# A change to a kernel

A Trainium2 kernel in raw Bass. Each change is traced through the code before it is run; then its result is given, and at the end why.

## The inputs

From the reference program:

~~~python
kernel_name = 'mk_seq_postln_d1_jaxref_r8_d8bcbc'
_drawn_inputs = setup_inputs
def setup_inputs(seed: int=0):
    np.random.seed(seed)
    _w = jnp.asarray
    def _L0_attn_setup():
        import jax, jax.numpy as jnp
        import numpy as np
        NUM_HEADS = 16
        key = jax.random.key(seed)
        ks = jax.random.split(key, 5)
        B, S, D = (2, 256, 128)
        q = jax.random.normal(ks[0], (B, S, D), dtype=jnp.float32)
        k = jax.random.normal(ks[1], (B, S, D), dtype=jnp.float32)
        v = jax.random.normal(ks[2], (B, S, D), dtype=jnp.float32)
        in_w = jax.random.normal(ks[3], (3 * D, D), dtype=jnp.float32) * 0.02
        qkv_bias = jnp.zeros((3 * D,), dtype=jnp.float32)
        out_w = jax.random.normal(ks[4], (D, D), dtype=jnp.float32) * 0.02
        out_b = jnp.zeros((D,), dtype=jnp.float32)
        return {'q': q, 'k': k, 'v': v, 'in_w': in_w, 'qkv_bias': qkv_bias, 'out_w': out_w, 'out_b': out_b}
    _L0_attn_in = _L0_attn_setup()
    def _L0_ffn_setup():
        import jax, jax.numpy as jnp
        import numpy as np
        DIM = 128
        HIDDEN = 384
        SCALE = 1.0 / 127.0
        def _dequant(w_int, dtype):
            return w_int.astype(dtype) * jnp.asarray(SCALE, dtype)
        key = jax.random.key(seed)
        k_x, k_g, k_u, k_d = jax.random.split(key, 4)
        x = jax.random.normal(k_x, (4, 256, DIM), dtype=jnp.float32)
        w_gate = jax.random.randint(k_g, (HIDDEN, DIM), -127, 128, dtype=jnp.int32)
        w_up = jax.random.randint(k_u, (HIDDEN, DIM), -127, 128, dtype=jnp.int32)
        w_down = jax.random.randint(k_d, (DIM, HIDDEN), -127, 128, dtype=jnp.int32)
        return {'x': x, 'w_gate': w_gate, 'w_up': w_up, 'w_down': w_down}
    _L0_ffn_in = _L0_ffn_setup()
    _d = {'L0_attn_q': _L0_attn_in['q'], 'L0_attn_k': _L0_attn_in['k'], 'L0_attn_v': _L0_attn_in['v'], 'L0_attn_in_w': _L0_attn_in['in_w'], 'L0_attn_qkv_bias': _L0_attn_in['qkv_bias'], 'L0_attn_out_w': _L0_attn_in['out_w'], 'L0_attn_out_b': _L0_attn_in['out_b'], 'L0_ffn_w_gate': _L0_ffn_in['w_gate'], 'L0_ffn_w_up': _L0_ffn_in['w_up'], 'L0_ffn_w_down': _L0_ffn_in['w_down']}
    _x0 = _d['L0_attn_q']
    _d['L0_attn_q'] = jax.random.normal(jax.random.fold_in(jax.random.key(seed), 1), (8, 512, 128), dtype=_x0.dtype)
    del _x0
    return _d
def setup_inputs(seed=0):
    import zlib
    import numpy as np
    out = dict(_drawn_inputs(seed))
    spreads = {'L0_attn_qkv_bias': (0.0, 0.1), 'L0_attn_out_b': (0.0, 0.1)}
    factors = {'L0_attn_in_w': 8.0}
    for name, (base, spread) in spreads.items():
        noise = np.random.default_rng([zlib.crc32(name.encode()), seed]).standard_normal(out[name].shape)
        drawn = base * np.exp(spread * noise) if base else spread * noise
        out[name] = jnp.asarray(drawn.astype(out[name].dtype))
    for name, factor in factors.items():
        out[name] = (out[name] * factor).astype(out[name].dtype)
    return out
~~~

## The kernel

This version passes the check below. Parts that the changes do not touch are left out, as marked.

~~~python
from contextlib import ExitStack
import numpy as np
import concourse.bass as bass
from concourse import mybir
ALU = mybir.AluOpType
ACT = mybir.ActivationFunctionType
AX = mybir.AxisListType
F32 = mybir.dt.float32
BF16 = mybir.dt.bfloat16
I32 = mybir.dt.int32
P = 128
H = 16
HD = 8
G = 4
J = H // G
NT = 4
EPS = 1e-5
WEIGHT_SCALE = 1.0 / 127.0
PRODUCTS = 6
ROWS = HD * PRODUCTS
SHIFT_ROW = 96
SCORE_ROWS = 96
BANKS = 3
OROWS = 32
TWO_ONES = float(np.uint32(0x3F803F80).view(np.float32))
def transformer_layer(nc, x, in_w, qkv_bias, out_w, out_b, w_gate, w_up, w_down, out):
    B, S, D = x.shape
    HID = w_gate.shape[0]
    C = HID // P
    assert D == P and S == NT * P and HID == C * P and D == H * HD
    SCALING = float(HD) ** 0.5
    q_scratch = nc.dram_tensor("q_scratch", (B, P, PRODUCTS, S), BF16, kind="Internal").ap()
    k_scratch = nc.dram_tensor("k_scratch", (B, P, PRODUCTS, S), BF16, kind="Internal").ap()
    o_scratch = nc.dram_tensor("o_scratch", (B, H, OROWS, S), F32, kind="Internal").ap()
    r_scratch = nc.dram_tensor("r_scratch", (B, H, S), F32, kind="Internal").ap()
# ... lines 36 to 39 left out
    with ExitStack() as ctx:
        def sb(name, shape, dt=F32):
            return ctx.enter_context(nc.sbuf_tensor(name, shape, dt))
        def psum(name, shape):
            return ctx.enter_context(nc.psum_tensor(name, shape, F32))
        def sem(name):
            return ctx.enter_context(nc.semaphore(name))
# ... lines 47 to 86 left out
        y2 = sb("y2", [P, NT, P])
        norm1, norm2 = ([sb(f"{name}{k}", [P, NT, *width]) for name, width in
                         (("stats", (6,)), ("mean_var", (2,)), ("var_eps", ()), ("rstd", ()))] for k in (1, 2))
# ... lines 90 to 98 left out
        ps_b = psum("ps_b", [P, BANKS, S])
        ps_a = psum("ps_a", [P, BANKS, S])
        ps_o = psum("ps_o", [P, S])
        ps_m = psum("ps_m", [P, S])
# ... lines 103 to 166 left out
        hidden_done = sem("hidden_done")
        down_made = sem("down_made")
        y2_made = sem("y2_made")
        y2_stats = sem("y2_stats")
        y2_mv = sem("y2_mv")
        var2_ready = sem("var2_ready")
        rstd2_ready = sem("rstd2_ready")
        result_made = sem("result_made")
        result_stored = sem("result_stored")
        LAST = B - 1
        EARLY = 2 * 16 - G * NT // 2
        def whole(i):
            known = isinstance(i, int)
            rest = not known or i >= 2
            post = not known or i >= 1
            v_ahead = not known or 1 <= i <= LAST - 1
            proj = not known or 1 <= i <= LAST - 2
            return rest, post, v_ahead, proj
        def since(tile, before):
            if tile >= BANKS or before == 0:
                return BANKS
            return min(n for n in range(tile + 1, tile + before + 1) if (before + tile - n) % BANKS == tile % BANKS)
        def exists(i, unit_ahead):
            return not isinstance(i, int) or G * i + unit_ahead < G * B
        def tiles_of(i, slot, j):
            if is_first(i):
                extra = (slot + 1) // 2
                first = EARLY + 4 * slot + j + extra
                count = 2 if j == J - 1 and slot % 2 == 0 else 1
                return [(a // 16, a // 4 % 4, a % 4, a) for a in range(first, first + count)]
            ahead = slot // NT + 2
            return [(ahead, slot % NT, j, 4 * slot + j)] if exists(i, ahead) else []
        CATCH_UP_TURNS = (2, 6, 9, 13)
        def is_first(i):
            return isinstance(i, int) and i == 0
        def is_last(i):
            return isinstance(i, int) and i == LAST
        UP_BANKS = (2, 0, 1)
        def rows(half):
            return (2 * half, 2 * half + 1), slice(2 * half * P, 2 * (half + 1) * P)
        def rounds(eng, batch_round):
            batch_round(0)
            batch_round(1)
            with eng.Fori(2, B - 2) as i:
                batch_round(i)
            batch_round(B - 2)
            batch_round(B - 1)
        block = ctx.enter_context(nc.Block())
        @block.sync
        def _(sp):
# ... lines 217 to 222 left out
            def load_x(n):
                sp.wait_ge(xT_made, n)
                sp.dma_start(x_in[:, :, :], x_rows[n]).then_inc(x_loaded, 16)
            def store_q(n):
                groups = ((5, 6), (3, 5), (0, 3)) if isinstance(n, int) else ((0, 3), (3, 5), (5, 6))
                for c, end in groups:
                    if not isinstance(n, int):
                        if c == 0:
                            sp.wait_ge(q_chain, 3 * n + 3)
                    elif c == 5:
                        sp.wait_ge(q_kept, 2 * n + 2)
                    else:
                        sp.wait_ge(q_chain, 3 * n + end - c)
                    sp.dma_start(q_scratch[n, :, c:end, :], q_parts[:, 0:end - c, :]).then_inc(q_stored, 16)
            def store_k(n):
                for part, c, end in ((0, 0, 3), (1, 3, 5), (2, 5, 6)):
                    if not isinstance(n, int):
                        if part == 0:
                            sp.wait_ge(k_chain, 3 * n + 3)
                    elif part == 0:
                        sp.wait_ge(k_kept, 2 * n + 2)
                    else:
                        sp.wait_ge(k_chain, 3 * n + 1 + part)
                    sp.dma_start(k_scratch[n, :, c:end, :],
                                 k_parts[:, part:part + 1, :].to_broadcast([P, end - c, S])).then_inc(k_stored, 16)
            def fill_stacks(i, ahead):
                n, g = i + ahead // G, ahead % G
                if g == 0 or isinstance(i, int):
                    sp.wait_ge(q_stored, 48 * n + 48)
                sp.dma_start(q_stack[0:ROWS, g, :, :], q_stacks[n, g]).then_inc(stack_filled[g], 16)
                if g == 0 or isinstance(i, int):
                    sp.wait_ge(k_stored, 48 * n + 48)
                sp.dma_start(k_stack[0:ROWS, g, :, :], k_stacks[n, g]).then_inc(stack_filled[g], 16)
            def fill_shift(i, ahead):
                g = ahead % G
                sp.wait_ge(shift_split, 2 * (G * i + ahead) + 2)
                for c in range(2):
                    row = q_stack[SHIFT_ROW + c:SHIFT_ROW + c + 1, g, :, :].rearrange("o j s -> o (j s)")
                    sp.dma_start(row, shift_parts[:, c, :]).then_inc(shift_filled[g], 16)
            def store_o(i, behind):
                g = G - behind
                sp.wait_ge(o_kept, G * i + g + 1)
                sp.dma_start(o_scratch[i, J * g:J * g + J].rearrange("j r s -> (j r) s"), o_raw[:, g % 2, :]
                             ).then_inc(o_stored[g % 2], 16)
# ... lines 267 to 279 left out
            def reload_x(n):
                if not isinstance(n, int) or n >= 1:
                    sp.wait_ge(x_bias_added, n)
                sp.dma_start(x_again[:, :, :], x_rows[n]).then_inc(x_reloaded, 16)
            def store_result(n):
                sp.wait_ge(result_made, n + 1)
                sp.dma_start(out_rows[n], result[:, :, :]).then_inc(result_stored, 16)
# ... lines 287 to 300 left out
            def batch_round(i):
                rest, post, v_ahead, proj = whole(i)
                for g in range(G):
# ... lines 304 to 309 left out
                    if g > 0:
                        if not (isinstance(i, int) and i == LAST):
                            store_o(i, G - g + 1)
                    elif post:
                        store_o(i - 1, 1)
                    if exists(i, g + 1) and not is_first(i):
# ... lines 316 to 331 left out
            for half in range(2):
                ts = slice(2 * half, 2 * half + 2)
                sp.wait_ge(result_made, LAST + half + 1)
                sp.dma_start(out_rows[LAST, :, ts, :], result[:, ts, :]).then_inc(result_stored, 16)
            sp.wait_ge(result_stored, 16 * (B + 1))
        @block.tensor
        def _(pe):
            pe.wait_ge(ident_made, 1)
            def keep_warm(count, bank):
                for _ in range(count):
                    pe.matmul(bank[:, 0:P], ident[:, :], ident[:, :], start=True, stop=True)
            def turn_ffn_weights():
                for w in range(3):
                    pe.wait_ge(w_scaled, w + 1)
                    if w == 0:
                        pe.wait_ge(w_ready, 2)
                    for c in range(C):
                        last = pe.transpose(ps_b[:, w, c * P:(c + 1) * P], w_deq[:, w, c, :], ident[:, :])
                    last.then_inc(w_transposed, 1)
            def turn_x(n, bank=ps_m):
                pe.wait_ge(x_loaded, 16 * n + 16)
                for t in range(NT):
                    last = pe.transpose(bank[:, t * P:(t + 1) * P], x_in[:, t, :], ident[:, :])
                last.then_inc(xT_made, 1)
            def project_q(n, bank):
                pe.wait_ge(xT_kept, n + 1)
                pe.matmul(bank, wT[:, 0, :], xT[:, :], start=True, stop=True).then_inc(q_made, 1)
            def project_k(n, bank):
                pe.matmul(bank, wT[:, 1, :], xT[:, :], start=True, stop=True).then_inc(k_made, 1)
            def project_v(bank):
                for t in range(NT):
                    last = pe.matmul(bank[:, t * P:(t + 1) * P], xT[:, t * P:(t + 1) * P], wT[:, 2, :],
                                     start=True, stop=True)
                last.then_inc(v_made, 1)
            def score_a(i, ahead, t, j, tile, before):
                g = ahead % G
                a = 16 * (G * i + ahead) + 4 * t + j
                free = a - since(tile, before) + 1
                if not isinstance(free, int) or free > 0:
                    pe.wait_ge(a_reduced, free)
                pe.matmul(ps_a[:, tile % BANKS, :], q_stack[0:SCORE_ROWS, g, j, t * P:(t + 1) * P],
                          k_stack[0:SCORE_ROWS, g, j, :], start=True, stop=True).then_inc(a_scored, 1)
            def wait_stack(i, ahead):
                pe.wait_ge(stack_filled[ahead % G], 32 * (i + ahead // G) + 32)
            def score_b(i, g, t, j):
                tile = 4 * (NT * g + t) + j
                free = 64 * i + tile - since(tile, 64) + 1
                if not isinstance(free, int) or free > 0:
                    pe.wait_ge(exp_done, free)
                pe.matmul(ps_b[:, tile % BANKS, :], k_stack[:, g, j, t * P:(t + 1) * P], q_stack[:, g, j, :],
                          start=True, stop=True).then_inc(b_scored, 1)
            def weigh_values(i, slot):
                g, t = slot // NT, slot % NT
                pe.wait_ge(exp_done, 4 * (16 * i + slot) + 4)
                if t == 0:
                    pe.wait_ge(v_filled, G * i + g + 1)
                    if not is_first(i):
                        if exists(i, g + 1):
                            split_of(i, g + 1)
                        else:
                            pe.wait_ge(o_kept, G * i + g)
                    elif g >= 1:
                        pe.wait_ge(o_kept, g)
                    else:
                        pe.wait_ge(q_kept, 6)
                for j in range(J):
                    last = pe.matmul(ps_o[OROWS * j:OROWS * j + OROWS, :], v_ones[:, g, t, j, :],
                                     probs[:, t % 2, j, :], start=(t == 0), stop=(t == NT - 1))
                last.then_inc(pv_done, 1)
            def turn_shift(i, ahead, bank):
                pe.wait_ge(a_reduced, 16 * (G * i + ahead) + 16)
                pe.transpose(bank[0:J * NT, 0:P], neg_max[:, ahead % 2, :], ident[:, :]).then_inc(shift_turned, 1)
            def project_out(ts, bank):
                for t in ts:
                    last = pe.matmul(bank[:, t * P:(t + 1) * P], oT_norm[:, t * P:(t + 1) * P], wT[:, 3, :],
                                     start=True, stop=True)
                last.then_inc(out_made, 1)
            def turn_x1(ts, bank):
                for t in ts:
                    last = pe.transpose(bank[:, t * P:(t + 1) * P], x1[:, t, :], ident[:, :])
                last.then_inc(x1T_made, 1)
            def gate(c, cols, bank):
                pe.matmul(bank[:, cols], gateT[:, c * P:(c + 1) * P], x1T[:, cols], start=True, stop=True
                          ).then_inc(gate_made, 1)
            def up(c, cols, bank):
                pe.matmul(bank[:, cols], upT[:, c * P:(c + 1) * P], x1T[:, cols], start=True, stop=True
                          ).then_inc(up_made, 1)
            def turn_outputs(g):
                pe.wait_ge(o_kept, G * LAST + g + 1)
                pe.wait_ge(a_reduced, 16 * G * B)
                if g >= 2:
                    pe.wait_ge(hidden_done, C * (LAST - 1) + UP_BANKS.index(g % BANKS) + 1)
                for t in range(NT):
                    last = pe.transpose(ps_a[:, g % BANKS, t * P:(t + 1) * P], o_raw[:, g % 2, t * P:(t + 1) * P],
                                        ident[:, :])
                last.then_inc(o_turned, 1)
            def down(half, bank):
                for t in (2 * half, 2 * half + 1):
                    for c in range(C):
                        last = pe.matmul(bank[:, t * P:(t + 1) * P], hidden[:, c, t * P:(t + 1) * P],
                                         downT[:, c, :], start=(c == 0), stop=(c == C - 1))
                last.then_inc(down_made, 1)
            turn_x(0)
            pe.wait_ge(w_loaded, 16)
            for c in range(2):
                last = pe.transpose(ps_b[:, 0, c * P:(c + 1) * P], in_w_sb[:, c, :], ident[:, :])
            last.then_inc(w_transposed, 1)
            pe.wait_ge(out_w_loaded, 16)
            pe.transpose(ps_b[:, 1, 0:P], in_w_sb[:, 2, :], ident[:, :])
            pe.transpose(ps_b[:, 1, P:2 * P], out_w_sb[:, :], ident[:, :]).then_inc(w_transposed, 1)
            pe.wait_ge(w_ready, 1)
            project_q(0, ps_a[:, 0, :])
            project_k(0, ps_a[:, 1, :])
            turn_x(1)
            pe.wait_ge(w_ready, 2)
            project_v(ps_a[:, 2, :])
            turn_ffn_weights()
            project_q(1, ps_o[:, :])
            project_k(1, ps_m[:, :])
            pe.wait_ge(w_ready, 5)
            project_v(ps_b[:, 0, :])
            pe.wait_ge(v_kept, 1)
            for a in range(EARLY):
                if a == 4:
                    turn_x(2, ps_b[:, 1, :])
                if a == 8:
                    pe.wait_ge(q_kept, 4)
                    project_q(2, ps_o[:, :])
                if a == 12:
# ... lines 461 to 465 left out
                if a == 16:
                    turn_shift(0, 0, ps_b[:, 2, :])
            pe.wait_ge(v_kept, 2)
            pe.wait_ge(xT_kept, 3)
            def split_of(i, ahead):
                pe.wait_ge(shift_split, 2 * (G * i + ahead) + 2)
            def misc(i, slot):
# ... lines 473 to 480 left out
                if slot == 1 and rest:
                    if v_ahead:
                        pe.wait_ge(v_kept, i + 2)
                    else:
                        up_taken(i - 2, C - 1)
                    pe.wait_ge(hidden_done, C * (i - 2) + C)
                    down(0, ps_m)
                if slot == 2 and rest:
                    pe.wait_ge(y2_made, 2 * (i - 2) + 1)
                    down(1, ps_m)
                if slot == 3 and proj:
                    if rest:
                        pe.wait_ge(y2_made, 2 * (i - 1))
                    else:
                        pe.wait_ge(v_kept, i + 2)
# ... lines 496 to 498 left out
                if slot == 5 and post:
                    if proj:
                        pe.wait_ge(q_kept, 2 * (i + 2) + 2)
                    else:
                        pe.wait_ge(y2_made, 2 * (i - 1))
                    pe.wait_ge(o_normed, i)
                    project_out(range(NT), ps_m)
                if slot == 6 and proj:
                    if post:
                        pe.wait_ge(y1_made, i)
                    else:
                        split_of(i, 2)
                    project_k(i + 2, ps_m[:, :])
                whole_bank = slice(0, S)
                if slot == 8 and post:
                    if proj:
                        pe.wait_ge(k_kept, 2 * (i + 2) + 2)
                    pe.wait_ge(x1_made, i)
                    turn_x1(range(NT), ps_m)
                if is_last(i):
                    c = (slot - 9) // 2
                    if slot in (9, 11, 13):
                        if c == 0:
                            pe.wait_ge(x1T_kept, i)
                        else:
                            pe.wait_ge(gated_done, C * n + c)
                        gate(c, whole_bank, ps_m)
                    if slot in (10, 12, 14):
                        if c == 0:
                            pe.wait_ge(a_reduced, 16 * G * B)
                        else:
                            pe.wait_ge(o_rows_made, c)
                        up(c, whole_bank, ps_a[:, UP_BANKS[c], :])
                    if slot in (8, 9, 13):
                        turn_outputs((8, 9, 13).index(slot))
                    return
                if slot == 9 and post:
                    pe.wait_ge(x1T_kept, i)
                    gate(0, whole_bank, ps_m)
                if slot == 10 and post:
                    pe.wait_ge(gated_done, C * n + 1)
                    up(0, whole_bank, ps_m)
                if slot == 12 and post:
                    up_taken(n, 0)
                    gate(1, whole_bank, ps_m)
                if slot == 13 and post:
                    pe.wait_ge(gated_done, C * n + 2)
                    up(1, whole_bank, ps_m)
                if slot == 14 and post:
                    up_taken(n, 1)
                    gate(2, whole_bank, ps_m)
                if slot == 15 and post:
                    pe.wait_ge(gated_done, C * n + 3)
                    up(2, whole_bank, ps_m)
            def up_taken(n, c):
                pe.wait_ge(up_kept, C * n + c + 1)
            def batch_round(i):
                before = {0: 0, 1: 6 * 16}.get(i, 64) if isinstance(i, int) else 64
                for slot in range(G * NT):
                    g, t = slot // NT, slot % NT
                    if t == 0:
                        pe.wait_ge(shift_filled[g], 32 * i + 32)
                    for j in range(J):
                        for ahead, query, head, tile in tiles_of(i, slot, j):
                            if query == 0 and head == 0:
                                wait_stack(i, ahead)
                            score_a(i, ahead, query, head, tile, before)
                        score_b(i, g, t, j)
                        if j == 1:
                            if slot > 0:
                                weigh_values(i, slot - 1)
                            elif not isinstance(i, int) or i > 0:
                                weigh_values(i - 1, G * NT - 1)
                            if is_first(i) and slot in CATCH_UP_TURNS:
                                ahead = CATCH_UP_TURNS.index(slot) + 1
                                split_of(i, ahead - 1)
                                if ahead == 1:
                                    pe.wait_ge(k_kept, 6)
                                turn_shift(i, ahead, ps_m)
                    if t == 0 and not is_first(i) and exists(i, g + 1):
                        pe.wait_ge(o_kept, G * i + g)
                        turn_shift(i, g + 1, ps_o)
                    misc(i, slot)
            rounds(pe, batch_round)
            weigh_values(LAST, G * NT - 1)
            turn_outputs(G - 1)
            keep_warm(4, ps_b[:, 0, :])
            pe.wait_ge(o_rows_made, G)
            pe.wait_ge(hidden_done, C * LAST)
            for half, bank in enumerate((ps_o, ps_a[:, 1, :])):
                for t in rows(half)[0]:
                    last = pe.transpose(bank[:, t * P:(t + 1) * P], o_rows[:, t, :], ident[:, :])
                last.then_inc(o_rows_turned, 1)
            keep_warm(3, ps_b[:, 0, :])
            for half, bank in enumerate((ps_a[:, 2, :], ps_m)):
                pe.wait_ge(o_rows_kept, half + 1)
                project_out(rows(half)[0], bank)
            for half in range(2):
                down(half, ps_a[:, half, :])
            for half, bank in enumerate((ps_o, ps_m)):
                pe.wait_ge(x1_made, LAST + half + 1)
                turn_x1(rows(half)[0], bank)
                if half == 0:
                    keep_warm(2, ps_b[:, 0, :])
            for half in range(2):
                cols = rows(half)[1]
                pe.wait_ge(x1T_kept, LAST + half + 1)
                for c in range(C):
                    if half:
                        pe.wait_ge(gated_done, C * LAST + c + 1)
                    gate(c, cols, ps_b[:, c, :])
                    if half:
                        pe.wait_ge(hidden_done, C * LAST + c + 1)
                    elif c == 0:
                        pe.wait_ge(y2_made, 2 * LAST)
                    up(c, cols, ps_a[:, c, :])
            for half, bank in enumerate((ps_o, ps_m)):
                pe.wait_ge(hidden_done, C * (LAST + half) + C)
                down(half, bank)
        @block.scalar
        def _(act):
            with nc.allow_non_contiguous_dma(reason="a bias per partition, 384 numbers once"):
                act.dma_start(bias_col[:, :], qkv_bias.rearrange("(c p) -> p c", p=P)).then_inc(bias_loaded, 16)
            bias_2d = qkv_bias.rearrange("(a n) -> a n", a=1)
            act.dma_start(v_bias[:, :], bias_2d[:, 2 * P:3 * P].to_broadcast([P, P])).then_inc(bias_loaded, 16)
            act.dma_start(o_bias[:, :], out_b.rearrange("(a n) -> a n", a=1).to_broadcast([P, P])
                          ).then_inc(bias_loaded, 16)
            def keep_weights(w, dst, src):
                act.wait_ge(w_transposed, w + 1)
                act.copy(dst, src).then_inc(w_ready, 1)
            def keep_xT(n, bank=ps_m[:, :]):
                act.wait_ge(xT_made, n + 1)
                if not isinstance(n, int) or n >= 1:
                    act.wait_ge(v_made, n)
                act.copy(xT[:, :], bank).then_inc(xT_kept, 1)
            def keep_q(n, bank):
                act.wait_ge(q_made, n + 1)
                if not isinstance(n, int) or n >= 1:
                    act.wait_ge(q_stored, 48 * n)
                act.activation(q_full[:, :], bank, ACT.Identity, bias=bias_q[:, :], scale=1.0 / SCALING
                               ).then_inc(q_kept, 1)
                act.activation(q_parts[:, 0, :], bank, ACT.Identity, bias=bias_q[:, :], scale=1.0 / SCALING
                               ).then_inc(q_kept, 1)
            def keep_k(n, bank):
                act.wait_ge(k_made, n + 1)
                if not isinstance(n, int) or n >= 1:
                    act.wait_ge(k_stored, 48 * n)
                act.activation(k_full[:, :], bank, ACT.Identity, bias=bias_col[:, 1:2]).then_inc(k_kept, 1)
                act.activation(k_parts[:, 0, :], bank, ACT.Identity, bias=bias_col[:, 1:2]
                               ).then_inc(k_kept, 1)
            def keep_v(n, bank):
                act.wait_ge(v_made, n + 1)
                if not isinstance(n, int) or n >= 1:
                    act.wait_ge(v_filled, G * n)
                act.copy(v_rows[:, :, :].rearrange("p t n -> p (t n)"), bank).then_inc(v_kept, 1)
            def exponentials(i, slot, j):
                s = 16 * i + slot
                act.wait_ge(b_scored, 4 * s + j + 1)
                if j == 0 and (not isinstance(s, int) or s >= 2):
                    act.wait_ge(pv_done, s - 1)
                act.activation(probs[:, slot % 2, j, :], ps_b[:, (4 * slot + j) % BANKS, :], ACT.Exp
                               ).then_inc(exp_done, 1)
            def keep_o(i, g):
                act.wait_ge(pv_done, NT * (G * i + g) + NT)
                if isinstance(i, int) and i == LAST and g >= 2:
                    act.wait_ge(o_turned, g - 1)
                elif not isinstance(i, int) or G * i + g >= 2:
                    act.wait_ge(o_stored[g % 2], 16 * (2 * i + g // 2))
                act.copy(o_raw[:, g % 2, :], ps_o[:, :]).then_inc(o_kept, 1)
            def keep_x1T(n):
                act.wait_ge(x1T_made, n + 1)
                act.copy(x1T[:, :], ps_m[:, :]).then_inc(x1T_kept, 1)
            def gate_tanh(n, c):
                act.wait_ge(gate_made, C * n + c + 1)
                if not isinstance(n, int) or C * n + c >= 1:
                    act.wait_ge(gated_done, C * n + c)
                act.activation(tanh[:, :], ps_m[:, :], ACT.Tanh, scale=0.5).then_inc(tanh_done, 1)
            def keep_up(n, c):
                act.wait_ge(up_made, C * n + c + 1)
                if not isinstance(n, int) or C * n + c >= 1:
                    act.wait_ge(hidden_done, C * n + c)
                act.copy(up_rows[:, :], ps_m[:, :]).then_inc(up_kept, 1)
            keep_xT(0)
            keep_weights(0, wT[:, 0:2, :].rearrange("p c n -> p (c n)"), ps_b[:, 0, 0:2 * P])
            act.wait_ge(bias_loaded, 48)
            act.mul(bias_q[:, :], bias_col[:, 0:1], 1.0 / SCALING).then_inc(bias_q_made, 1)
            keep_weights(1, wT[:, 2:4, :].rearrange("p c n -> p (c n)"), ps_b[:, 1, 0:2 * P])
            act.wait_ge(bias_q_made, 1)
            keep_q(0, ps_a[:, 0, :])
            keep_k(0, ps_a[:, 1, :])
            keep_v(0, ps_a[:, 2, :])
            keep_xT(1)
            keep_weights(2, gateT[:, :], ps_b[:, 0, 0:C * P])
            keep_weights(3, upT[:, :], ps_b[:, 1, 0:C * P])
            keep_weights(4, downT[:, :, :].rearrange("p c n -> p (c n)"), ps_b[:, 2, 0:C * P])
            keep_q(1, ps_o[:, :])
            keep_v(1, ps_b[:, 0, :])
            keep_k(1, ps_m[:, :])
            keep_xT(2, ps_b[:, 1, :])
            keep_q(2, ps_o[:, :])
            keep_k(2, ps_m[:, :])
            def batch_round(i):
                rest, post, v_ahead, proj = whole(i)
                for slot in range(G * NT):
# ... lines 703 to 722 left out
                    if t == 0 and g > 0:
                        keep_o(i, g - 1)
                    elif t == 0 and (not isinstance(i, int) or i > 0):
                        keep_o(i - 1, G - 1)
                    exponentials(i, slot, 2)
                    exponentials(i, slot, 3)
            rounds(act, batch_round)
            keep_o(LAST, G - 1)
            for half, bank in enumerate((ps_o, ps_a[:, 1, :])):
                cols = rows(half)[1]
                act.wait_ge(o_rows_turned, half + 1)
                act.wait_ge(out_made, LAST)
                act.copy(oT_norm[:, cols], bank[:, cols]).then_inc(o_rows_kept, 1)
            for half, bank in enumerate((ps_o, ps_m)):
                cols = rows(half)[1]
                act.wait_ge(x1T_made, LAST + half + 1)
                act.copy(x1T[:, cols], bank[:, cols]).then_inc(x1T_kept, 1)
            for half in range(2):
                cols = rows(half)[1]
                for c in range(C):
                    act.wait_ge(gate_made, C * (LAST + half) + c + 1)
                    act.activation(probs[:, 0, c, cols], ps_b[:, c, cols], ACT.Tanh, scale=0.5
                                   ).then_inc(tanh_done, 1)
        @block.vector
        def _(dve):
# ... lines 748 to 750 left out
            def split_parts(n, full, rest, parts, kept, chain):
                dve.wait_ge(kept, 2 * n + 2)
                dve.tensor_tensor(rest[:, :], full[:, :], parts[:, 0, :], ALU.subtract).then_inc(chain, 1)
                dve.wait_ge(chain, 3 * n + 1)
                dve.tensor_copy(parts[:, 1, :], rest[:, :]).then_inc(chain, 1)
                dve.wait_ge(chain, 3 * n + 2)
                dve.tensor_tensor(parts[:, 2, :], rest[:, :], parts[:, 1, :], ALU.subtract).then_inc(chain, 1)
            def maxima(i, ahead, t, j, tile):
                a = 16 * (G * i + ahead) + 4 * t + j
                dve.wait_ge(a_scored, a + 1)
                dve.tensor_reduce(neg_max[:, ahead % 2, NT * j + t:NT * j + t + 1], ps_a[:, tile % BANKS, :],
                                  AX.X, ALU.max, negate=True).then_inc(a_reduced, 1)
            def split_shift(i, ahead, bank):
# ... lines 764 to 773 left out
            def reciprocals(n):
                dve.wait_ge(o_loaded, 32 * n + 32)
                if not isinstance(n, int) or n >= 1:
                    dve.wait_ge(recip_stored, 16 * n)
                dve.reciprocal(recips[:, :], sums[:, :]).then_inc(recip_done, 1)
            def moments(y, norm, ts, done):
                for t in ts:
                    last = dve.bn_stats(norm[0][:, t, :], y[:, t, :])
                last.then_inc(done, 1)
            def aggregate(norm, ts, aggregated):
                for t in ts:
                    last = dve.bn_aggr(norm[1][:, t, :], norm[0][:, t, :])
                last.then_inc(aggregated, 1)
            def normalize(dst, y, norm, ts, done):
                for t in ts:
                    last = dve.tensor_scalar(dst[:, t, :], y[:, t, :], norm[1][:, t, 0:1], norm[3][:, t:t + 1],
                                             ALU.subtract, ALU.mult)
                last.then_inc(done, 1)
            def residual_1(ts, bank):
                dve.tensor_tensor(y1[:, ts[0]:ts[-1] + 1, :], bank.rearrange("p (t n) -> p t n", n=P),
                                  x_biased[:, ts[0]:ts[-1] + 1, :], ALU.add).then_inc(y1_made, 1)
            def gate_product(n, c, t, bank, out):
                dve.wait_ge(tanh_done, C * n + c + 1)
                if not isinstance(n, int) or C * n + c >= 1:
                    dve.wait_ge(hidden_done, C * n + c)
                dve.scalar_tensor_tensor(out=out, in0=t, scalar=1.0, in1=bank, op0=ALU.add, op1=ALU.mult
                                         ).then_inc(gated_done, 1)
            def residual_2(n, half, bank):
                dve.wait_ge(down_made, 2 * n + half + 1)
                ts = slice(2 * half, 2 * half + 2)
                dve.tensor_tensor(y2[:, ts, :], bank[:, 2 * half * P:2 * (half + 1) * P]
                                  .rearrange("p (t n) -> p t n", t=2), x1[:, ts, :], ALU.add
                                  ).then_inc(y2_made, 1)
            def finish_rows(n):
                dve.wait_ge(rstd2_ready, n + 1)
                if not isinstance(n, int) or n >= 1:
                    dve.wait_ge(result_stored, 16 * n)
                normalize(result, y2, norm2, range(NT), result_made)
            def gate_and_up(n, c):
                dve.wait_ge(up_made, C * n + c + 1)
                dve.wait_ge(gated_done, C * n + c + 1)
                dve.wait_ge(down_made, 2 * n)
                dve.tensor_tensor(hidden[:, c, :], gated[:, :], ps_a[:, UP_BANKS[c], :], ALU.mult).then_inc(hidden_done, 1)
            def finish_heads(g):
                dve.wait_ge(o_turned, g + 1)
                turned = ps_a[:, g % BANKS, :].rearrange("p (t j r) -> p t j r", t=NT, j=J)
                dve.reciprocal(recip_cols[:, g, :, :], turned[:, :, :, HD]).then_inc(recip_cols_made, 1)
                dve.wait_ge(recip_cols_made, g + 1)
                dve.tensor_tensor(o_rows[:, :, g * J * HD:(g + 1) * J * HD].rearrange("p t (j d) -> p t j d", j=J),
                                  turned[:, :, :, 0:HD],
                                  recip_cols[:, g, :, :].rearrange("p t (j o) -> p t j o", o=1)
                                  .to_broadcast([P, NT, J, HD]), ALU.mult).then_inc(o_rows_made, 1)
# ... lines 826 to 831 left out
            for a in range(EARLY):
                maxima(0, a // 16, a // 4 % 4, a % 4, a)
                if a == 16:
                    split_shift(0, 0, ps_b[:, 2, :])
            def batch_round(i):
                rest, post, v_ahead, proj = whole(i)
                for slot in range(G * NT):
                    g, t = slot // NT, slot % NT
                    def take(j):
                        for ahead, query, head, tile in tiles_of(i, slot, j):
                            maxima(i, ahead, query, head, tile)
                    if slot in (2, 3) and rest:
                        residual_2(i - 2, slot - 2, ps_m)
                    if slot in (4, 5) and rest:
                        if slot == 4:
                            dve.wait_ge(y2_made, 2 * (i - 1))
                        moments(y2, norm2, rows(slot - 4)[0], y2_stats)
                    if slot == 6 and post:
                        dve.wait_ge(out_made, i)
# ... lines 851 to 859 left out
                    if slot == 9 and rest:
                        dve.wait_ge(y2_stats, 2 * (i - 1))
                    take(0)
                    if slot == 9 and rest:
                        aggregate(norm2, range(NT), y2_mv)
                    if slot == 7 and post:
                        aggregate(norm1, range(NT), y1_mv)
                    take(1)
                    if is_first(i) and slot in CATCH_UP_TURNS:
                        split_shift(i, CATCH_UP_TURNS.index(slot) + 1, ps_m)
                    if slot == 3 and post:
                        reciprocals(i - 1)
                    if isinstance(i, int) and i == LAST:
                        if slot == 9:
                            dve.wait_ge(x1T_made, LAST)
                            dve.tensor_copy(x1T[:, :], ps_m[:, :]).then_inc(x1T_kept, 1)
                        if slot in (11, 13, 15):
                            gate_and_up(LAST - 1, (11, 13, 15).index(slot))
                    gates = (10, 12, 14) if is_last(i) else (10, 13, 15)
                    if slot in gates and post:
                        gate_product(i - 1, gates.index(slot), tanh[:, :], ps_m[:, :], gated[:, :])
                    take(2)
                    if slot == 6 and post:
                        dve.wait_ge(y1_made, i)
                        moments(y1, norm1, range(NT), y1_stats)
                    late = t == 0 and not is_first(i) and exists(i, g + 1)
                    if late and slot == 8:
                        split_shift(i, g + 1, ps_o)
                    take(3)
                    if late and slot != 8:
                        split_shift(i, g + 1, ps_o)
                    if isinstance(i, int) and i == LAST:
                        if slot == 9:
                            finish_heads(0)
                        if slot in (10, 14):
                            finish_heads((10, 14).index(slot) + 1)
            rounds(dve, batch_round)
            finish_heads(G - 1)
            dve.wait_ge(x_bias_added, B)
            for half, bank in enumerate((ps_a[:, 2, :], ps_m)):
                ts, cols = rows(half)
                dve.wait_ge(out_made, LAST + half + 1)
                residual_1(ts, bank[:, cols])
                dve.wait_ge(y1_made, LAST + half + 1)
                moments(y1, norm1, ts, y1_stats)
                dve.wait_ge(y1_stats, LAST + half + 1)
                aggregate(norm1, ts, y1_mv)
            for half in range(2):
                ts, cols = rows(half)
                dve.wait_ge(down_made, 2 * (LAST - 1) + half + 1)
                residual_2(LAST - 1, half, ps_a[:, half, :])
            dve.wait_ge(y2_made, 2 * LAST)
            for half in range(2):
                dve.wait_ge(rstd1_ready, LAST + half + 1)
                normalize(x1, y1, norm1, rows(half)[0], x1_made)
            for half in range(2):
                moments(y2, norm2, rows(half)[0], y2_stats)
            dve.wait_ge(y2_stats, 2 * LAST)
            aggregate(norm2, range(NT), y2_mv)
            def gate_and_up_half(half, c):
                cols = rows(half)[1]
                n = C * (LAST + half)
                if c < C:
                    dve.wait_ge(tanh_done, n + c + 1)
                    dve.scalar_tensor_tensor(out=probs[:, 1, c, cols], in0=probs[:, 0, c, cols], scalar=1.0,
                                             in1=ps_b[:, c, cols], op0=ALU.add, op1=ALU.mult
                                             ).then_inc(gated_done, 1)
                if c > 0:
                    dve.wait_ge(up_made, n + c)
                    dve.wait_ge(gated_done, n + c)
                    dve.tensor_tensor(hidden[:, c - 1, cols], probs[:, 1, c - 1, cols], ps_a[:, c - 1, cols],
                                      ALU.mult).then_inc(hidden_done, 1)
            for half in range(2):
                for c in range(C + 1):
                    gate_and_up_half(half, c)
            dve.wait_ge(result_made, LAST)
            for half, bank in enumerate((ps_o, ps_m)):
                ts = rows(half)[0]
                residual_2(LAST, half, bank)
                dve.wait_ge(y2_made, 2 * LAST + half + 1)
                moments(y2, norm2, ts, y2_stats)
                dve.wait_ge(y2_stats, 2 * LAST + half + 1)
                aggregate(norm2, ts, y2_mv)
                if half:
                    dve.wait_ge(result_stored, 16 * LAST)
                    dve.wait_ge(rstd2_ready, B)
                    normalize(result, y2, norm2, rows(0)[0], result_made)
            dve.wait_ge(rstd2_ready, B + 1)
            normalize(result, y2, norm2, rows(1)[0], result_made)
        @block.gpsimd
        def _(pool):
# ... lines 951 to 963 left out
            def split_parts(n, full, rest, parts, kept, chain):
                pool.wait_ge(kept, 2 * n + 2)
                pool.tensor_tensor(rest[:, :], full[:, :], parts[:, 0, :], ALU.subtract).then_inc(chain, 1)
                pool.wait_ge(chain, 3 * n + 1)
                pool.tensor_tensor(parts[:, 1, :], rest[:, :], one[:, :].to_broadcast([P, S]), ALU.mult
                                   ).then_inc(chain, 1)
                pool.wait_ge(chain, 3 * n + 2)
                pool.tensor_tensor(parts[:, 2, :], rest[:, :], parts[:, 1, :], ALU.subtract).then_inc(chain, 1)
            def lay_values(i, ahead):
                g = ahead % G
                cols = slice(J * HD * g, J * HD * (g + 1))
                pool.wait_ge(v_kept, i + ahead // G + 1)
                pool.tensor_tensor(v_ones[:, g, :, :, 0:HD],
                                   v_rows[:, :, cols].rearrange("p t (j d) -> p t j d", j=J),
                                   v_bias[:, cols].rearrange("p (o j d) -> p o j d", o=1, j=J)
                                   .to_broadcast([P, NT, J, HD]), ALU.add).then_inc(v_filled, 1)
            def add_out_bias(n):
                pool.wait_ge(x_reloaded, 16 * n + 16)
                if not isinstance(n, int) or n >= 1:
                    pool.wait_ge(y1_made, n)
                pool.tensor_tensor(x_biased[:, :, :], x_again[:, :, :],
                                   o_bias[:, :].rearrange("p (o n) -> p o n", o=1).to_broadcast([P, NT, P]),
                                   ALU.add).then_inc(x_bias_added, 1)
            def divide_o(n):
                pool.wait_ge(recip_loaded, 16 * n + 16)
                pool.wait_ge(o_loaded, 32 * n + 32)
                if not isinstance(n, int) or n >= 1:
                    pool.wait_ge(out_made, n)
                pool.tensor_tensor(oT_norm[:, :], oT[:, :], recip_rows[:, :], ALU.mult).then_inc(o_normed, 1)
            def inverse_deviation(n, norm, aggregated, var_ready, ready, tiles=range(NT)):
                _, mean_var, var_eps, rstd = norm
                ts = slice(tiles[0], tiles[-1] + 1)
                pool.wait_ge(aggregated, n + 1)
                pool.tensor_tensor(var_eps[:, ts], mean_var[:, ts, 1], eps[:, ts], ALU.add).then_inc(var_ready, 1)
                pool.wait_ge(var_ready, n + 1)
                pool.tensor_tensor(rstd[:, ts], var_eps[:, ts], minus_half[:, ts], ALU.pow).then_inc(ready, 1)
            def multiply_up(n, c):
                pool.wait_ge(gated_done, C * n + c + 1)
                pool.wait_ge(up_kept, C * n + c + 1)
                if c == 0 and (not isinstance(n, int) or n >= 1):
                    pool.wait_ge(down_made, 2 * n)
                pool.tensor_tensor(hidden[:, c, :], gated[:, :], up_rows[:, :], ALU.mult).then_inc(hidden_done, 1)
            for g in range(G):
                lay_values(0, g)
# ... lines 1008 to 1010 left out
            def batch_round(i):
                rest, post, v_ahead, proj = whole(i)
                for g in range(G):
                    if g == 0 and rest:
                        multiply_up(i - 2, 2)
                    if exists(i, g + 3) and not (is_first(i) and g == 0):
                        pool.wait_ge(pv_done, NT * (G * i + g))
                        lay_values(i, g + 3)
                    if g == 0 and post:
                        add_out_bias(i - 1)
                    if g == 1:
                        if post:
                            divide_o(i - 1)
                        if proj:
                            split_parts(i + 2, q_full, q_rest, q_parts, q_kept, q_chain)
                        if post:
                            inverse_deviation(i - 1, norm1, y1_mv, var1_ready, rstd1_ready)
                    if g == 2 and proj:
                        split_parts(i + 2, k_full, k_rest, k_parts, k_kept, k_chain)
                    if g == 2 and rest:
                        inverse_deviation(i - 2, norm2, y2_mv, var2_ready, rstd2_ready)
                    if isinstance(i, int) and i == LAST:
                        if g == 2:
                            add_out_bias(i)
                    elif g == 2 and post:
                        multiply_up(i - 1, 0)
                    elif g == 3 and post:
                        multiply_up(i - 1, 1)
            rounds(pool, batch_round)
            for half in range(2):
                inverse_deviation(LAST + half, norm1, y1_mv, var1_ready, rstd1_ready, rows(half)[0])
            inverse_deviation(LAST - 1, norm2, y2_mv, var2_ready, rstd2_ready)
            pool.wait_ge(rstd2_ready, LAST)
            pool.wait_ge(result_stored, 16 * (LAST - 1))
            for t in range(NT):
                last = pool.tensor_scalar(result[:, t, :], y2[:, t, :], norm2[1][:, t, 0:1], norm2[3][:, t:t + 1],
                                          ALU.subtract, ALU.mult)
            last.then_inc(result_made, 1)
            for half in range(2):
                inverse_deviation(LAST + half, norm2, y2_mv, var2_ready, rstd2_ready, rows(half)[0])
_INS = ['L0_attn_q', 'L0_attn_in_w', 'L0_attn_qkv_bias', 'L0_attn_out_w', 'L0_attn_out_b',
        'L0_ffn_w_gate', 'L0_ffn_w_up', 'L0_ffn_w_down']
def kernel(**inputs):
    import numpy as _np
    import concourse.bacc as _bacc
    from concourse import mybir as _mybir
    from concourse.bass_utils import run_bass_kernel_spmd as _run
    nc = _bacc.Bacc("TRN2", target_bir_lowering=False, num_devices=1)
    arrays, args = {}, []
    for name in _INS:
        a = _np.ascontiguousarray(inputs[name])
        arrays[f"in_{name}_dram"] = a
        args.append(nc.dram_tensor(f"in_{name}_dram", a.shape, _mybir.dt.from_np(a.dtype), kind="ExternalInput").ap())
    shape = inputs['L0_attn_q'].shape
    out = nc.dram_tensor("out_0_dram", shape, _mybir.dt.from_np(_np.dtype('float32')), kind="ExternalOutput").ap()
    transformer_layer(nc, *args, out)
    r = _run(nc, [arrays], core_ids=[0])
    return r.results[0]["out_0_dram"]
~~~

## The check

Each version is built for the chip and then run in the instruction-level simulator with its race detector on. The run must end, and the outputs must be finite and agree with the reference within bounds. A version can fail by a data race, a semaphore race, a deadlock, NaN or inf, wrong values, a read of memory that it has not written, or a refusal by the build. The simulator fills memory that was never written with NaN and refuses most reads of bytes that still belong to an earlier tile.

## Change 1, to the kernel above

~~~diff
--- before.py
+++ after.py
@@ -426,11 +426,13 @@
                                         ident[:, :])
                 last.then_inc(o_turned, 1)
             def down(half, bank):
-                for t in (2 * half, 2 * half + 1):
+                down_tiles(rows(half)[0], bank).then_inc(down_made, 1)
+            def down_tiles(ts, bank):
+                for t in ts:
                     for c in range(C):
                         last = pe.matmul(bank[:, t * P:(t + 1) * P], hidden[:, c, t * P:(t + 1) * P],
                                          downT[:, c, :], start=(c == 0), stop=(c == C - 1))
-                last.then_inc(down_made, 1)
+                return last
             turn_x(0)
             pe.wait_ge(w_loaded, 16)
             for c in range(2):
@@ -531,6 +533,9 @@
                         up(c, whole_bank, ps_a[:, UP_BANKS[c], :])
                     if slot in (8, 9, 13):
                         turn_outputs((8, 9, 13).index(slot))
+                    if slot == 15:
+                        pe.wait_ge(hidden_done, C * LAST)
+                        down(0, ps_m)
                     return
                 if slot == 9 and post:
                     pe.wait_ge(x1T_kept, i)
@@ -581,25 +586,25 @@
                     misc(i, slot)
             rounds(pe, batch_round)
             weigh_values(LAST, G * NT - 1)
+            down_tiles((2,), ps_b[:, 0, :])
             turn_outputs(G - 1)
-            keep_warm(4, ps_b[:, 0, :])
+            down_tiles((3,), ps_b[:, 0, :]).then_inc(down_made, 1)
             pe.wait_ge(o_rows_made, G)
-            pe.wait_ge(hidden_done, C * LAST)
             for half, bank in enumerate((ps_o, ps_a[:, 1, :])):
                 for t in rows(half)[0]:
                     last = pe.transpose(bank[:, t * P:(t + 1) * P], o_rows[:, t, :], ident[:, :])
                 last.then_inc(o_rows_turned, 1)
-            keep_warm(3, ps_b[:, 0, :])
+            keep_warm(3, ps_b[:, 2, :])
             for half, bank in enumerate((ps_a[:, 2, :], ps_m)):
                 pe.wait_ge(o_rows_kept, half + 1)
+                pe.wait_ge(y2_made, 2 * (LAST - 1) + 1)
                 project_out(rows(half)[0], bank)
-            for half in range(2):
-                down(half, ps_a[:, half, :])
             for half, bank in enumerate((ps_o, ps_m)):
                 pe.wait_ge(x1_made, LAST + half + 1)
                 turn_x1(rows(half)[0], bank)
                 if half == 0:
-                    keep_warm(2, ps_b[:, 0, :])
+                    keep_warm(2, ps_b[:, 2, :])
+            pe.wait_ge(y2_made, 2 * LAST)
             for half in range(2):
                 cols = rows(half)[1]
                 pe.wait_ge(x1T_kept, LAST + half + 1)
@@ -609,8 +614,6 @@
                     gate(c, cols, ps_b[:, c, :])
                     if half:
                         pe.wait_ge(hidden_done, C * LAST + c + 1)
-                    elif c == 0:
-                        pe.wait_ge(y2_made, 2 * LAST)
                     up(c, cols, ps_a[:, c, :])
             for half, bank in enumerate((ps_o, ps_m)):
                 pe.wait_ge(hidden_done, C * (LAST + half) + C)
@@ -894,7 +897,16 @@
                         if slot in (10, 14):
                             finish_heads((10, 14).index(slot) + 1)
             rounds(dve, batch_round)
+            dve.wait_ge(down_made, 2 * (LAST - 1) + 1)
+            residual_2(LAST - 1, 0, ps_m)
             finish_heads(G - 1)
+            dve.wait_ge(down_made, 2 * LAST)
+            residual_2(LAST - 1, 1, ps_b[:, 0, :])
+            dve.wait_ge(y2_made, 2 * LAST)
+            for half in range(2):
+                moments(y2, norm2, rows(half)[0], y2_stats)
+            dve.wait_ge(y2_stats, 2 * LAST)
+            aggregate(norm2, range(NT), y2_mv)
             dve.wait_ge(x_bias_added, B)
             for half, bank in enumerate((ps_a[:, 2, :], ps_m)):
                 ts, cols = rows(half)
@@ -905,17 +917,8 @@
                 dve.wait_ge(y1_stats, LAST + half + 1)
                 aggregate(norm1, ts, y1_mv)
             for half in range(2):
-                ts, cols = rows(half)
-                dve.wait_ge(down_made, 2 * (LAST - 1) + half + 1)
-                residual_2(LAST - 1, half, ps_a[:, half, :])
-            dve.wait_ge(y2_made, 2 * LAST)
-            for half in range(2):
                 dve.wait_ge(rstd1_ready, LAST + half + 1)
                 normalize(x1, y1, norm1, rows(half)[0], x1_made)
-            for half in range(2):
-                moments(y2, norm2, rows(half)[0], y2_stats)
-            dve.wait_ge(y2_stats, 2 * LAST)
-            aggregate(norm2, range(NT), y2_mv)
             def gate_and_up_half(half, c):
                 cols = rows(half)[1]
                 n = C * (LAST + half)
@@ -1037,9 +1040,9 @@
                     elif g == 3 and post:
                         multiply_up(i - 1, 1)
             rounds(pool, batch_round)
+            inverse_deviation(LAST - 1, norm2, y2_mv, var2_ready, rstd2_ready)
             for half in range(2):
                 inverse_deviation(LAST + half, norm1, y1_mv, var1_ready, rstd1_ready, rows(half)[0])
-            inverse_deviation(LAST - 1, norm2, y2_mv, var2_ready, rstd2_ready)
             pool.wait_ge(rstd2_ready, LAST)
             pool.wait_ge(result_stored, 16 * (LAST - 1))
             for t in range(NT):
~~~

### Trace

1. Diff in order.
 - `down` now calls `down_tiles(ts, bank)`, which returns the last matmul. The increment of `down_made` stays in `down`.
 - PE `misc`, last batch, slot 15: a wait on `hidden_done` and `down(0, ps_m)`.
 - PE tail: tile 2 and tile 3 of the same product go to `ps_b[:, 0, :]` around `turn_outputs(G - 1)`. The `hidden_done` wait and one `keep_warm` go. The other `keep_warm` calls move to `ps_b[:, 2, :]`. A `y2_made` wait enters the `project_out` loop, `down` into `ps_a` goes, and the wait for `2 * LAST` moves ahead of the gate loop.
 - DVE tail: `residual_2(LAST - 1, ·)`, moments and aggregate of norm2 move ahead of norm1's work.
 - Pool tail: norm2's `inverse_deviation(LAST - 1)` moves first.

2. Constants: B=8, LAST=7, C=3. `rows(0)[0]` is (0, 1) and `rows(1)[0]` is (2, 3), so `down` covers the same tiles as before. `down_tiles` is defined after `down` but before any call. `last` is returned, so `.then_inc` has an instruction to act on.

3. Can PE hang at slot 15 on `hidden_done` 21? The producers are DVE `gate_and_up(6, c)` at slots 11, 13, 15, reaching 19, 20, 21. The last needs `up_made` 21 (PE slot 14), `gated_done` 21 (DVE slot 14, after gate 2 of PE slot 13 and its tanh) and `down_made` 12 (PE slot 2).
 Ahead of it, `finish_heads(2)` needs `o_turned` 3, from PE slot 13. `tiles_of(7, 15, j)` is empty, since ahead is 5 and 28+5 is not below 32.
 The ACT lines that place `gate_tanh` are left out. The printed ACT slot 15 needs only `b_scored` up to 512, issued before `misc`, and `pv_done` 126, from the weighing issued in slot 14. No printed wait points past PE slot 15.

4. Does `down(0, ps_m)` overwrite a live ps_m? Its previous content is gate 2, read by ACT tanh and by DVE `gate_product`. That product waits `tanh_done` 21 and increments `gated_done` to 21; `gate_and_up(6, 2)` waits for that before making `hidden_done` 21. Both reads end before PE passes `pe.wait_ge(hidden_done, C * LAST)`. The same wait covers all three chunks of `hidden`.

5. Bank `ps_b[:, 0, :]`: the last score tile is 63, and 63 % 3 = 0, so exactly this bank holds the final scores. `weigh_values(LAST, 15)` waits `exp_done` for 4*(112+15)+4 = 512, the last exponential. `down_tiles((2,), …)` follows that wait on the same PE queue, so the ACT read is over. Bank 2 (tile 62), now used by `keep_warm`, is released by it too.

6. Two groups share bank 0: tile 2 in columns 256:384, tile 3 in 384:512. Tile 3's `start` clears the bank's written bits. The Trainium skill's PSUM page says such a clear removes bits and not data; tile 2's three matmuls have all been issued and, as matmuls complete in program order, no later addition to it exists. Its sums survive. The increment on tile 3's last matmul brings `down_made` to 14 and covers tile 2 for the same reason.

7. Removed tail wait on `hidden_done` 21: it protected `ps_a[:, 1, :]`, where up 2 sits (`UP_BANKS[2]` = 1), before the `o_rows` transposes. Slot 15 now makes the same wait earlier on the same queue. `turn_outputs(3)` writes bank 0 and asks for `hidden_done` 18+1+1 = 20, which is up 1's reader.

8. Does the new order form a cycle? DVE: `down_made` 13 (PE slot 15), `finish_heads(3)` on `o_turned` 4, then `down_made` 14. PE: down 0, weighing, tile 2, `turn_outputs(3)`, tile 3, then `o_rows_made` 4. `turn_outputs(3)` needs `o_kept` 32; ACT supplies it from `pv_done` and `o_turned` 2. PE waits for DVE only after issuing everything DVE needs for `o_rows_made`.
 `y2_made` 13 comes from the residual ahead of `finish_heads(3)`. Everything advances.

9. Are the residual reads protected from the next PE writes? ps_m is next written by `project_out` for half 1, after `pe.wait_ge(y2_made, 2 * (LAST - 1) + 1)`, that is 13. `ps_b[:, 0, :]` is next written by `gate(0, …)`, after `pe.wait_ge(y2_made, 2 * LAST)`, 14. Between these, PE writes ps_o, `ps_a` banks 1 and 2, and `ps_b` bank 2. No other engine shares a bank with these reads.
 Banks 0 to 2 of `ps_a` in the tail's `up`: bank 0 was last read by `finish_heads(3)` (`o_rows_made` 4), bank 1 by ACT (`o_rows_kept` 2), bank 2 by `residual_1` (before `x1_made`). All three waits precede.

10. `x1` and `hidden`: `residual_2(6, ·)` needs batch 6's x1. PE waited `x1_made` 7 before its slot 8 transposes, so `down_made` 13 carries that completion to DVE. The new x1 is written after `dve.wait_ge(y2_made, 2 * LAST)`. `hidden` is rewritten by `gate_and_up_half` only after DVE passed `down_made` 14.

11. y2 and norm2: the call site of `finish_rows` for batch 5 is left out, though it can only lie in the rounds. It precedes the new residual on DVE's strict FIFO, and `down_made` 13 follows the later `gate_and_up(6, 2)`. Moments wait on `y2_made` 14 and aggregate on `y2_stats` 14, so the two read-after-write pairs have semaphores, as the Trainium skill's VectorE page demands.

12. Pool: norm2 for n=6 waits `y2_mv` 7. DVE issues that aggregate before asking for `x_bias_added` 8, which Pool made in its last round at g == 2. Then Pool takes `y1_mv` 8 and 9, which do not depend on its later work. The result for batch 6 reads y2 before DVE passes `result_made` 7 and overwrites it. Could an earlier Pool write of `rstd` overtake `finish_rows(5)`? `y2_mv` 7 comes from later in DVE's queue, so it cannot.

13. Counts at the end: `down_made` 13, 14, then 15, 16; `y2_made` likewise; `y2_mv` 7, 8, 9. Each has one engine as producer, and the final waits keep their values.

14. Weighing: no printed line leaves an unordered access, cycle or stale operand. The riskiest access is tile 2 landing in the bank of score tile 63, closed by `pe.wait_ge(exp_done, 4 * (16 * i + slot) + 4)`. A pass is expected, with the unseen ACT lines as the remaining doubt.

Verdict before the run: it passes the check (chance of passing: 92 in 100).

### Result

The version passed the check.

## Why change 1 passed

A near version failed with a data race:

~~~text
PsumBankConflict: PSUM bank conflict (core 0): DVE READ(ps_b) and the earlier PE WRITE(ps_b) both use PSUM bank 0, partitions 0-31, and nothing orders them: the earlier instruction is PE instruction #1866 and engine DVE is only synchronized with PE instructions through #1859.
Prior Instruction I-3038 :  PE Matmult out=[dt.float32@ps_b_set:[[1536, 128], [1, 128]]] in=[dt.float32@ident_set:[[128, 128], [1, 128]], dt.float32@ident_set:[[128, 128], [1, 128]]] start_tensor_calc=True stop_tensor_calc=True tile_size=(128, 128) tile_position=(0, 0) 
[cut]
~~~

From that version to this one:

~~~diff
--- before.py
+++ after.py
@@ -595,15 +595,14 @@
                     last = pe.transpose(bank[:, t * P:(t + 1) * P], o_rows[:, t, :], ident[:, :])
                 last.then_inc(o_rows_turned, 1)
-            keep_warm(3, ps_b[:, 0, :])
+            keep_warm(3, ps_b[:, 2, :])
             for half, bank in enumerate((ps_a[:, 2, :], ps_m)):
                 pe.wait_ge(o_rows_kept, half + 1)
                 pe.wait_ge(y2_made, 2 * (LAST - 1) + 1)
                 project_out(rows(half)[0], bank)
-            keep_warm(14, ps_b[:, 1, :])
             for half, bank in enumerate((ps_o, ps_m)):
                 pe.wait_ge(x1_made, LAST + half + 1)
                 turn_x1(rows(half)[0], bank)
                 if half == 0:
-                    keep_warm(2, ps_b[:, 0, :])
+                    keep_warm(2, ps_b[:, 2, :])
             pe.wait_ge(y2_made, 2 * LAST)
             for half in range(2):
~~~

`residual_2(LAST - 1, 1, ps_b[:, 0, :])` now reads a `ps_b` bank on DVE while PE runs ahead. DVE holds for `dve.wait_ge(down_made, 2 * LAST)`, which orders it only after tile 3's last matmul. PE's next writes into that bank must therefore wait for the read, and `pe.wait_ge(y2_made, 2 * LAST)` does that for `gate(0, …)`. The three fillers after the `o_rows` transposes have no such wait, so `keep_warm(3, ps_b[:, 2, :])` must use another bank. Bank 2 was freed by the `exp_done` 512 wait.

The near version kept that call on `ps_b[:, 0, :]`. Its message names a PE write with `ident` as both operands in bank 0 and a DVE read of `ps_b`, synchronized through PE #1859. Likely #1859 is tile 3's last matmul: four transposes and three fillers make seven, giving #1866. The part of the message shown does not print the DVE instruction. The filler writes columns 0:128 and the residual reads 256:512, so the two share a bank but no bytes; the Trainium skill's PSUM page gives the same rule, by bank and quadrant, and says that a colliding read mostly returns wrong data even at disjoint columns.

`keep_warm(2, …)` also moved, but it follows `x1_made`, which DVE raises after `y2_made` 14. The repair also drops `keep_warm(14, ps_b[:, 1, :])`, which writes bank 1 and so is not the write that the message names. In the kernel before the change, DVE read no `ps_b` bank beside these fillers; this residual read `ps_a`.

On a chip. No chip run of this version is shown, and a pass in the simulator leaves that open.

The trace in hindsight. Step 9 decided it: it follows the two residual reads to the next PE write of each bank and puts the fillers in bank 2. One slip there: "PE writes ps_o, `ps_a` banks 1 and 2, and `ps_b` bank 2" omits `ps_m`, which `turn_x1(rows(half)[0], bank)` also writes for half 1, after `x1_made` 9; the conclusion stands. Step 8 is too broad in "PE waits for DVE only after issuing everything DVE needs for `o_rows_made`": slot 15 waits for DVE's `hidden_done` 21 before `turn_outputs(G - 1)`, a wait that step 3 had already shown to be met. Steps 3 and 4 rest on left-out ACT lines for `gate_tanh`, and step 11 on an unseen `finish_rows` call. The pass settles these for the simulator only. The other recounted numbers hold: 512, 126, 20, 21, 32.

To carry over. When a result moves into a PSUM bank that filler matmuls also use, check each filler against the reader's wait on the other engine: disjoint columns of one bank and quadrant do not order them, so a filler that this wait does not cover needs another bank or quadrant, or a wait for the read.
